# First full version of a graph-attention layer with residual and layer norm, in four hand-synchronised phases: projection and adjacency transpose, exponential tables, masked aggregation, output projection

A Trainium2 kernel in raw Bass, reviewed for correctness before it was run.

## The reference

~~~python
import numpy as np
import jax
import jax.numpy as jnp
def _softmax(x, axis=-1):
    return jax.nn.softmax(x, axis=axis)
def _gelu(x):
    return jax.nn.gelu(x, approximate=True)
def _silu(x):
    return jax.nn.silu(x)
def _sigmoid(x):
    return jax.nn.sigmoid(x)
def _layernorm(x, axis=-1, eps=1e-5):
    m = jnp.mean(x, axis=axis, keepdims=True)
    v = jnp.var(x, axis=axis, keepdims=True)
    return (x - m) / jnp.sqrt(v + eps)
def _scatter_add(tgt, idx, src, axis=0):
    return tgt.at[idx].add(src)
def _segment_sum(src, seg, n):
    return jax.ops.segment_sum(src, seg, n)
kernel_name = 'mk_adj_resnorm_d1_adj_1024_871dae'
def setup_inputs(seed: int = 0):
    np.random.seed(seed)
    _w = jnp.asarray
    def _rec_inputs():
        import jax
        import jax.numpy as jnp
        _gk = jax.random.key(seed)
        x = -0.0002928 + 1 * jax.random.normal(jax.random.fold_in(_gk, 1), (4096, 1024), jnp.float32)
        _a = jax.random.bernoulli(jax.random.fold_in(_gk, 2), 0.00195312, (4096, 4096))
        _af = _a.astype(jnp.float32)
        adj = _af
        return x, adj
    x, adj = _rec_inputs()
    def _L0_gnn_setup():
        import jax, jax.numpy as jnp
        import numpy as np
        N = 4096
        D_IN = 1024
        H = 16
        DH = D_IN // H
        ALPHA = 0.2
        MASK_VAL = -65500.0
        key = jax.random.key(seed)
        ks = jax.random.split(key, 7)
        x = jax.random.normal(ks[0], (N, D_IN), dtype=jnp.float32)
        adj = jax.random.randint(ks[1], (N, N), 0, 2).astype(jnp.float32)
        s = 1.0 / np.sqrt(D_IN)
        W_seq = jax.random.normal(ks[2], (D_IN, D_IN), dtype=jnp.float32) * s
        a1 = jax.random.normal(ks[3], (DH,), dtype=jnp.float32) / np.sqrt(DH)
        a2 = jax.random.normal(ks[4], (DH,), dtype=jnp.float32) / np.sqrt(DH)
        W_out = jax.random.normal(ks[5], (D_IN, D_IN), dtype=jnp.float32) * s
        b_out = jax.random.normal(ks[6], (D_IN,), dtype=jnp.float32) * 0.01
        return {'x': x, 'adj': adj, 'W_seq': W_seq, 'a1': a1, 'a2': a2, 'W_out': W_out, 'b_out': b_out}
    _L0_gnn_all = _L0_gnn_setup()
    _L0_gnn_in = {k: v for k, v in _L0_gnn_all.items() if k in ('W_seq', 'a1', 'a2', 'W_out', 'b_out', )}
    del _L0_gnn_all
    return {
        "x": x,
        "adj": adj,
        "L0_gnn_W_seq": _L0_gnn_in["W_seq"],
        "L0_gnn_a1": _L0_gnn_in["a1"],
        "L0_gnn_a2": _L0_gnn_in["a2"],
        "L0_gnn_W_out": _L0_gnn_in["W_out"],
        "L0_gnn_b_out": _L0_gnn_in["b_out"],
    }
def reference(x, adj, L0_gnn_W_seq, L0_gnn_a1, L0_gnn_a2, L0_gnn_W_out, L0_gnn_b_out):
    import jax
    import jax.numpy as jnp
    def _L0_gnn_ref(x, adj, W_seq, a1, a2, W_out, b_out):
        import jax, jax.numpy as jnp
        import numpy as np
        N = 4096
        D_IN = 1024
        H = 16
        DH = D_IN // H
        ALPHA = 0.2
        MASK_VAL = -65500.0
        seq = (x @ W_seq).reshape(N, H, DH)
        score1 = jnp.einsum('nhd,d->hn', seq, a1)
        score2 = jnp.einsum('nhd,d->hn', seq, a2)
        scores = score1[:, :, None] + score2[:, None, :]
        scores = jax.nn.leaky_relu(scores, negative_slope=ALPHA)
        scores = scores + (1.0 - adj)[None, :, :] * MASK_VAL
        attn = jax.nn.softmax(scores, axis=-1)
        hidden = jnp.einsum('hij,jhd->ihd', attn, seq).reshape(N, D_IN)
        hidden = hidden @ W_out + b_out
        return jax.nn.elu(hidden)
    x = _layernorm(x + _L0_gnn_ref(x, adj, L0_gnn_W_seq, L0_gnn_a1, L0_gnn_a2, L0_gnn_W_out, L0_gnn_b_out), axis=-1)
    return x
_drawn_inputs = setup_inputs
def setup_inputs(seed=0):
    import zlib
    import numpy as np
    out = dict(_drawn_inputs(seed))
    spreads = {}
    factors = {'L0_gnn_b_out': 6.668}
    for name, (base, spread) in spreads.items():
        noise = np.random.default_rng([zlib.crc32(name.encode()), seed]).standard_normal(out[name].shape)
        drawn = base * np.exp(spread * noise) if base else spread * noise
        out[name] = jnp.asarray(drawn.astype(out[name].dtype))
    for name, factor in factors.items():
        out[name] = (out[name] * factor).astype(out[name].dtype)
    return out
~~~

## The kernel

A first version; none has passed the check yet.

The kernel replaces the 4096 × 4096 softmax of each head by a factored form: `exp(leaky(s1+s2))` splits into column factors held in fp16 high/low tables and row factors in `row_ac`. The only per-edge work left is a 0/1 mask telling which edges fall on the negative side. The mask is built partly on VectorE (`is_lt`, then `mult`) and partly on ScalarE as a steep sigmoid, and TensorE sums the tables under the mask and under the plain adjacency. Projection scores come from extra columns of `w`, rows without edges are turned into all-ones rows, and a last phase does `W_out`, ELU, the residual and the layer norm.

~~~python
from contextlib import ExitStack
import concourse.bass as bass
from concourse import mybir
ALU = mybir.AluOpType
ACT = mybir.ActivationFunctionType
AX = mybir.AxisListType
F32 = mybir.dt.float32
F16 = mybir.dt.float16
BF16 = mybir.dt.bfloat16
P = 128
HEADS = 16
ALPHA = 0.2
EPS = 1e-5
LIFT = 256.0
STEP_GAIN = 2.0 ** 60
def gat_layer(nc, x, adj, w_seq, a1, a2, w_out, b_out, out):
    N, D = x.shape
    DH = D // HEADS
    NT = N // P
    KT = D // P
    SEQ = D + 2 * HEADS
    SC = SEQ // 3
    AUG = DH + 1
    HALF = 2 * AUG
    XC = 2 * HALF
    IT = 4
    IB = IT * P
    NB = N // IB
    GJ = 8
    NG = NT // GJ
    JA = 5
    ACCW = XC + HALF
    seq_d = nc.dram_tensor("seq_scratch", (N, SEQ), F32).ap()
    adjT_d = nc.dram_tensor("adjT_scratch", (NT, P, NT * P), BF16).ap()
    table_d = nc.dram_tensor("table_scratch", (HEADS, P, NT * XC), F16).ap()
    s1row_d = nc.dram_tensor("score1_rows_scratch", (HEADS * NT, P), F32).ap()
    hid_d = nc.dram_tensor("hidden_scratch", (N, D), F32).ap()
    outer = ExitStack()
    with outer:
        def keep(name, shape, dt):
            return outer.enter_context(nc.sbuf_tensor(name, shape, dt))
        identf = keep("identf", [P, P], F32)
        identb = keep("identb", [P, P], BF16)
        ones16 = keep("ones16", [HEADS, P], F32)
        row_ac = keep("row_ac", [P, 2, NT, HEADS], F32)
        neg_s2 = keep("neg_s2", [P, NT, HEADS], F32)
        step_bias = keep("step_bias", [P, NT, HEADS], F32)
        project_and_transpose(nc, x, adj, w_seq, a1, a2, seq_d, adjT_d, identf, identb, ones16,
                              N, D, DH, NT, KT, SEQ, SC)
        tables(nc, seq_d, table_d, s1row_d, identf, ones16, row_ac, neg_s2, step_bias,
               N, D, DH, NT, SEQ, AUG, HALF, XC)
        attention(nc, adjT_d, table_d, s1row_d, hid_d, row_ac, neg_s2, step_bias,
                  N, D, DH, NT, AUG, HALF, XC, IT, IB, NB, GJ, NG, JA, ACCW)
        output_layer(nc, x, w_out, b_out, hid_d, out, identf, N, D, NT, KT)
def project_and_transpose(nc, x, adj, w_seq, a1, a2, seq_d, adjT_d, identf, identb, ones16,
                          N, D, DH, NT, KT, SEQ, SC):
    BLK = 8
    NQ = NT // BLK
    with ExitStack() as ctx:
        def sb(name, shape, dt):
            return ctx.enter_context(nc.sbuf_tensor(name, shape, dt))
        def ps(name, shape, dt):
            return ctx.enter_context(nc.psum_tensor(name, shape, dt))
        def sem(name):
            return ctx.enter_context(nc.semaphore(name))
        w = sb("w", [P, KT, SEQ], F32)
        avec = sb("avec", [P, 2, DH], F32)
        wa_tmp = sb("wa_tmp", [P, HEADS, DH], F32)
        xin = sb("xin", [P, 2, D], F32)
        xT = sb("xT", [P, 2, KT, P], F32)
        adj_in = sb("adj_in", [P, 2, N], F32)
        adj_b = sb("adj_b", [P, 2, N], BF16)
        degree = sb("degree", [P, 2], F32)
        no_edge = sb("no_edge", [P, 2], F32)
        adjT = sb("adjT", [P, 2, NT, P], BF16)
        seq = sb("seq", [P, 2, SEQ], F32)
        xT_ps = ps("xT_ps", [P, KT, P], F32)
        adjT_ps = ps("adjT_ps", [P, 2, BLK, P], BF16)
        seq_ps = ps("seq_ps", [P, 3, 512], F32)
        ident_made = sem("ident_made")
        w_in = sem("w_in")
        a_in = sem("a_in")
        wa_mul = sem("wa_mul")
        wa_sum = sem("wa_sum")
        x_in = [sem("x_in0"), sem("x_in1")]
        adj_arrived = [sem("adj_in0"), sem("adj_in1")]
        x_turned = sem("x_turned")
        xT_copied = sem("xT_copied")
        adj_cast = sem("adj_cast")
        no_edge_found = sem("no_edge_found")
        adj_fixed = sem("adj_fixed")
        adj_turned = sem("adj_turned")
        adjT_copied = sem("adjT_copied")
        seq_done = sem("seq_done")
        seq_copied = sem("seq_copied")
        seq_out = [sem("seq_out0"), sem("seq_out1")]
        adjT_out = [sem("adjT_out0"), sem("adjT_out1")]
        block = ctx.enter_context(nc.Block())
        @block.gpsimd
        def _(pool):
            pool.memset(identf[:, :], 0.0).then_inc(ident_made, 1)
            pool.memset(identb[:, :], 0.0).then_inc(ident_made, 1)
            pool.memset(ones16[:, :], 1.0).then_inc(ident_made, 1)
            pool.wait_ge(ident_made, 3)
            for m in (identf, identb):
                pool.affine_select(out=m[:, :], in_=m[:, :], compare_op=ALU.not_equal, fill=1.0,
                                   base=0, pattern=[[-1, P]], channel_multiplier=1).then_inc(ident_made, 1)
        @block.sync
        def _(sp):
            sp.dma_start(avec[:, 0, :], a2.partition_broadcast(P)).then_inc(a_in, 16)
            sp.dma_start(avec[:, 1, :], a1.partition_broadcast(P)).then_inc(a_in, 16)
            for k in range(KT):
                sp.dma_start(w[:, k, 0:D], w_seq[k * P:(k + 1) * P, :]).then_inc(w_in, 16)
            def loads(t, tt, par, first):
                if not first:
                    sp.wait_ge(x_turned, t - 1)
                sp.dma_start(xin[:, par, :], x[bass.ds(t * P, P), :]).then_inc(x_in[par], 16)
                if not first:
                    sp.wait_ge(adj_cast, t - 1)
                sp.dma_start(adj_in[:, par, :], adj[bass.ds(t * P, P), :]).then_inc(adj_arrived[par], 16)
            def stores(t, par):
                sp.wait_ge(seq_copied, t + 1)
                sp.dma_start(seq_d[bass.ds(t * P, P), :], seq[:, par, :]).then_inc(seq_out[par], 16)
                sp.wait_ge(adjT_copied, NQ * (t + 1))
                sp.dma_start(adjT_d[bass.ds(t, 1), :, :].rearrange("o p f -> (o p) f"),
                             adjT[:, par, :, :].rearrange("p j i -> p (j i)")).then_inc(adjT_out[par], 16)
            loads(0, 0, 0, True)
            loads(1, 0, 1, True)
            stores(0, 0)
            with sp.Fori(1, NT // 2) as tt:
                loads(2 * tt, tt, 0, False)
                stores(2 * tt - 1, 1)
                loads(2 * tt + 1, tt, 1, False)
                stores(2 * tt, 0)
            stores(NT - 1, 1)
            for par in range(2):
                sp.wait_ge(seq_out[par], 16 * (NT // 2))
                sp.wait_ge(adjT_out[par], 16 * (NT // 2))
        @block.tensor
        def _(pe):
            pe.wait_ge(ident_made, 5)
            def tile(t, tt, par, first, very_first):
                pe.wait_ge(x_in[par], 16 * (tt + 1))
                if not very_first:
                    pe.wait_ge(xT_copied, t)
                for k in range(KT):
                    mm = pe.transpose(xT_ps[:, k, :], xin[:, par, k * P:(k + 1) * P], identf[:, :])
                mm.then_inc(x_turned, 1)
                pe.wait_ge(adj_fixed, t + 1)
                for q in range(NQ):
                    if not (very_first and q < 2):
                        pe.wait_ge(adjT_copied, NQ * t + q - 1)
                    for b in range(BLK):
                        j = q * BLK + b
                        mm = pe.transpose(adjT_ps[:, q % 2, b, :], adj_b[:, par, j * P:(j + 1) * P], identb[:, :])
                    mm.then_inc(adj_turned, 1)
                if very_first:
                    pe.wait_ge(w_in, 16 * KT)
                    pe.wait_ge(wa_sum, 2 * KT)
                else:
                    pe.wait_ge(seq_copied, t)
                pe.wait_ge(xT_copied, t + 1)
                for k in range(KT):
                    for c in range(3):
                        mm = pe.matmul(seq_ps[:, c, 0:SC], xT[:, par, k, :], w[:, k, c * SC:(c + 1) * SC],
                                       start=(k == 0), stop=(k == KT - 1))
                mm.then_inc(seq_done, 1)
            tile(0, 0, 0, True, True)
            tile(1, 0, 1, True, False)
            with pe.Fori(1, NT // 2) as tt:
                tile(2 * tt, tt, 0, False, False)
                tile(2 * tt + 1, tt, 1, False, False)
        @block.vector
        def _(dve):
            dve.wait_ge(a_in, 32)
            n = 0
            dve.wait_ge(w_in, 16 * KT)
            for k in range(KT):
                for s in range(2):
                    if n:
                        dve.wait_ge(wa_sum, n)
                    dve.tensor_tensor(wa_tmp[:, :, :], w[:, k, 0:D].rearrange("p (h d) -> p h d", h=HEADS),
                                      avec[:, s:s + 1, :].broadcast_to([P, HEADS, DH]), ALU.mult).then_inc(wa_mul, 1)
                    n += 1
                    dve.wait_ge(wa_mul, n)
                    dve.tensor_reduce(w[:, k, D + s * HEADS:D + (s + 1) * HEADS], wa_tmp[:, :, :],
                                      AX.X, ALU.add).then_inc(wa_sum, 1)
            def tile(t, tt, par, first):
                dve.wait_ge(x_turned, t + 1)
                if not first:
                    dve.wait_ge(seq_done, t - 1)
                dve.tensor_copy(xT[:, par, :, :], xT_ps[:, :, :]).then_inc(xT_copied, 1)
                dve.wait_ge(adj_cast, t + 1)
                dve.tensor_scalar(no_edge[:, par:par + 1], degree[:, par:par + 1], 0.0, None,
                                  ALU.is_equal).then_inc(no_edge_found, 1)
                dve.wait_ge(no_edge_found, t + 1)
                dve.tensor_scalar(adj_b[:, par, :], adj_b[:, par, :], no_edge[:, par:par + 1], None,
                                  ALU.max).then_inc(adj_fixed, 1)
                if not first:
                    dve.wait_ge(adjT_out[par], 16 * tt)
                for q in range(NQ):
                    dve.wait_ge(adj_turned, NQ * t + q + 1)
                    dve.tensor_copy(adjT[:, par, q * BLK:(q + 1) * BLK, :],
                                    adjT_ps[:, q % 2, :, :]).then_inc(adjT_copied, 1)
            tile(0, 0, 0, True)
            tile(1, 0, 1, True)
            with dve.Fori(1, NT // 2) as tt:
                tile(2 * tt, tt, 0, False)
                tile(2 * tt + 1, tt, 1, False)
        @block.scalar
        def _(act):
            def cast(t, tt, par, first):
                act.wait_ge(adj_arrived[par], 16 * (tt + 1))
                if not first:
                    act.wait_ge(adj_turned, NQ * (t - 1))
                act.activation(adj_b[:, par, :], adj_in[:, par, :], ACT.Copy,
                               accum_out=degree[:, par:par + 1]).then_inc(adj_cast, 1)
            def evacuate(t, tt, par, first):
                act.wait_ge(seq_done, t + 1)
                if not first:
                    act.wait_ge(seq_out[par], 16 * tt)
                act.copy(seq[:, par, :].rearrange("p (c s) -> p c s", c=3), seq_ps[:, :, 0:SC]).then_inc(seq_copied, 1)
            cast(0, 0, 0, True)
            cast(1, 0, 1, True)
            evacuate(0, 0, 0, True)
            with act.Fori(1, NT // 2) as tt:
                cast(2 * tt, tt, 0, False)
                act.wait_ge(seq_done, 2 * tt)
                act.wait_ge(seq_out[1], 16 * (tt - 1))
                act.copy(seq[:, 1, :].rearrange("p (c s) -> p c s", c=3), seq_ps[:, :, 0:SC]).then_inc(seq_copied, 1)
                cast(2 * tt + 1, tt, 1, False)
                evacuate(2 * tt, tt, 0, False)
            evacuate(NT - 1, NT // 2 - 1, 1, False)
def tables(nc, seq_d, table_d, s1row_d, identf, ones16, row_ac, neg_s2, step_bias,
           N, D, DH, NT, SEQ, AUG, HALF, XC):
    HQ = P // NT
    with ExitStack() as ctx:
        def sb(name, shape, dt):
            return ctx.enter_context(nc.sbuf_tensor(name, shape, dt))
        def ps(name, shape, dt):
            return ctx.enter_context(nc.psum_tensor(name, shape, dt))
        def sem(name):
            return ctx.enter_context(nc.semaphore(name))
        scores = sb("scores", [P, NT, 2, HEADS], F32)
        part_max = sb("part_max", [P, HEADS], F32)
        head_max = sb("head_max", [HEADS, 1], F32)
        diag_max = sb("diag_max", [HEADS, HEADS], F32)
        max_s2 = sb("max_s2", [P, HEADS], F32)
        shifted = sb("shifted", [P, NT, HEADS], F32)
        bound = sb("bound", [P, NT, HEADS], F32)
        powers = sb("powers", [P, 2, NT, HEADS], F32)
        exps = sb("exps", [P, 2, NT, HEADS], F32)
        expo = sb("expo", [P, 2, NT, HEADS], F32)
        s1_flip = sb("s1_flip", [P, HEADS // HQ, P], F32)
        values = sb("values", [P, 2, NT, DH], F32)
        full = sb("full", [P, 2, NT, HALF], F32)
        table = sb("table", [P, 2, NT, XC], F16)
        small_ps = ps("small_ps", [P, P], F32)
        max_ps = ps("max_ps", [P, HEADS], F32)
        s1_ps = ps("s1_ps", [P, HEADS // HQ, P], F32)
        scores_in = sem("scores_in")
        step = sem("step")
        max_turned = sem("max_turned")
        max_spread = sem("max_spread")
        s1_turned = sem("s1_turned")
        s1_copied = sem("s1_copied")
        expo_ready = sem("expo_ready")
        exp_done = sem("exp_done")
        values_in = [sem("values_in0"), sem("values_in1")]
        full_ready = sem("full_ready")
        parts = sem("parts")
        high_ready = sem("high_ready")
        low_ready = sem("low_ready")
        table_out = [sem("table_out0"), sem("table_out1")]
        s1_out = sem("s1_out")
        block = ctx.enter_context(nc.Block())
        seq_v = seq_d.rearrange("(t p) c -> p t c", p=P)
        @block.sync
        def _(sp):
            sp.dma_start(scores[:, :, :, :].rearrange("p t s h -> p t (s h)"), seq_v[:, :, D:SEQ]).then_inc(scores_in, 16)
            for h in range(HEADS):
                par = h % 2
                if h >= 2:
                    sp.wait_ge(parts, 4 * (h - 1))
                sp.dma_start(values[:, par, :, :], seq_v[:, :, h * DH:(h + 1) * DH]).then_inc(values_in[par], 16)
                if h >= 1:
                    sp.wait_ge(low_ready, h)
                    sp.dma_start(table_d[h - 1, :, :], table[:, 1 - par, :, :].rearrange("p t c -> p (t c)")
                                 ).then_inc(table_out[1 - par], 16)
                if h == 0:
                    sp.wait_ge(s1_copied, 1)
                    sp.dma_start(s1row_d.rearrange("(k q) i -> q k i", q=P), s1_flip[:, :, :]).then_inc(s1_out, 16)
            sp.wait_ge(low_ready, HEADS)
            sp.dma_start(table_d[HEADS - 1, :, :], table[:, 1, :, :].rearrange("p t c -> p (t c)")).then_inc(table_out[1], 16)
            sp.wait_ge(table_out[0], 16 * (HEADS // 2))
            sp.wait_ge(table_out[1], 16 * (HEADS // 2))
            sp.wait_ge(s1_out, 16)
        @block.tensor
        def _(pe):
            pe.wait_ge(step, 2)
            pe.transpose(small_ps[0:HEADS, :], part_max[:, :], identf[:, :]).then_inc(max_turned, 1)
            pe.wait_ge(step, 4)
            pe.matmul(max_ps[:, :], ones16[:, :], diag_max[:, :], start=True, stop=True).then_inc(max_spread, 1)
            for k in range(HEADS // HQ):
                mm = pe.transpose(s1_ps[:, k, :], bound[:, :, :].rearrange("p t h -> p (t h)")[:, k * P:(k + 1) * P],
                                  identf[:, :])
            mm.then_inc(s1_turned, 1)
        @block.vector
        def _(dve):
            s2 = scores[:, :, 0, :]
            s1 = scores[:, :, 1, :]
            dve.wait_ge(scores_in, 16)
            dve.tensor_copy(bound[:, :, :].rearrange("p t h -> p (t h)").rearrange("p (h t) -> p t h", h=HEADS),
                            s1).then_inc(step, 1)
            dve.tensor_reduce(part_max[:, :], s2.rearrange("p t h -> p h t"), AX.X, ALU.max).then_inc(step, 1)
            dve.wait_ge(max_turned, 1)
            dve.tensor_reduce(head_max[:, :], small_ps[0:HEADS, :], AX.X, ALU.max).then_inc(step, 1)
            dve.wait_ge(step, 3)
            dve.tensor_scalar(diag_max[:, :], identf[0:HEADS, 0:HEADS], head_max[:, 0:1], None, ALU.mult).then_inc(step, 1)
            dve.tensor_scalar(neg_s2[:, :, :], s2, -1.0, None, ALU.mult).then_inc(step, 1)
            dve.tensor_scalar(step_bias[:, :, :], s2, -STEP_GAIN, None, ALU.mult).then_inc(step, 1)
            dve.wait_ge(max_spread, 1)
            dve.tensor_copy(max_s2[:, :], max_ps[:, :]).then_inc(step, 1)
            dve.wait_ge(s1_turned, 1)
            dve.tensor_copy(s1_flip[:, :, :], s1_ps[:, :, :]).then_inc(s1_copied, 1)
            dve.wait_ge(step, 7)
            m = max_s2[:, None, :].broadcast_to([P, NT, HEADS])
            dve.tensor_tensor(shifted[:, :, :], s2, m, ALU.subtract).then_inc(step, 1)
            dve.tensor_tensor(bound[:, :, :], s1, m, ALU.add).then_inc(step, 1)
            dve.wait_ge(step, 9)
            dve.tensor_scalar(expo[:, 0, :, :], bound[:, :, :], 0.0, 1.0 - ALPHA, ALU.min, ALU.mult).then_inc(expo_ready, 1)
            dve.tensor_scalar(expo[:, 1, :, :], bound[:, :, :], 0.0, ALPHA - 1.0, ALU.max, ALU.mult).then_inc(expo_ready, 1)
            dve.wait_ge(exp_done, 2)
            dve.tensor_scalar(powers[:, :, :, :], exps[:, :, :, :], LIFT, None, ALU.mult).then_inc(step, 1)
            dve.wait_ge(step, 10)
            for h in range(HEADS):
                par = h % 2
                dve.wait_ge(values_in[par], 16 * (h // 2 + 1))
                if h >= 2:
                    dve.wait_ge(high_ready, h - 1)
                    dve.wait_ge(low_ready, h - 1)
                for s in range(2):
                    f = powers[:, s, :, h:h + 1]
                    dve.tensor_tensor(full[:, par, :, s * AUG:s * AUG + DH], values[:, par, :, :],
                                      f.broadcast_to([P, NT, DH]), ALU.mult).then_inc(parts, 1)
                    dve.tensor_copy(full[:, par, :, s * AUG + DH:(s + 1) * AUG], f).then_inc(parts, 1)
                dve.wait_ge(high_ready, h + 1)
                dve.tensor_tensor(table[:, par, :, HALF:XC], full[:, par, :, :], table[:, par, :, 0:HALF],
                                  ALU.subtract).then_inc(low_ready, 1)
        @block.scalar
        def _(act):
            act.wait_ge(step, 9)
            act.activation(exps[:, 0, :, :], shifted[:, :, :], ACT.Exp).then_inc(exp_done, 1)
            act.activation(exps[:, 1, :, :], shifted[:, :, :], ACT.Exp, scale=ALPHA).then_inc(exp_done, 1)
            act.wait_ge(expo_ready, 2)
            act.activation(row_ac[:, :, :, :], expo[:, :, :, :], ACT.Exp)
            for h in range(HEADS):
                par = h % 2
                act.wait_ge(parts, 4 * (h + 1))
                if h >= 2:
                    act.wait_ge(table_out[par], 16 * (h // 2))
                act.copy(table[:, par, :, 0:HALF], full[:, par, :, :]).then_inc(high_ready, 1)
def attention(nc, adjT_d, table_d, s1row_d, hid_d, row_ac, neg_s2, step_bias,
              N, D, DH, NT, AUG, HALF, XC, IT, IB, NB, GJ, NG, JA, ACCW):
    with ExitStack() as ctx:
        def sb(name, shape, dt):
            return ctx.enter_context(nc.sbuf_tensor(name, shape, dt))
        def sem(name):
            return ctx.enter_context(nc.semaphore(name))
        adjT = sb("adjT_blk", [P, 2, IT, NT, P], BF16)
        table = sb("table_h", [P, 2, NT, XC], F16)
        s1 = sb("score1_row", [P, 2, IB], F32)
        below = sb("below", [P, 2, JA, IB], BF16)
        mask = sb("mask", [P, 2, GJ, IB], BF16)
        sums = sb("sums", [P, IT, ACCW], F32)
        mixed = sb("mixed", [P, IT, HALF], F32)
        posit = sb("posit", [P, IT, AUG], F32)
        recip = sb("recip", [P, IT], F32)
        hidden = sb("hidden", [P, 2, IT, D], F32)
        acc = ctx.enter_context(nc.psum_tensor("acc", [P, 2, IT, 512], F32))
        adjT_in = [sem("adjT_in0"), sem("adjT_in1")]
        table_in = [sem("table_in0"), sem("table_in1")]
        s1_in = [sem("s1_in0"), sem("s1_in1")]
        below_ready = sem("below_ready")
        stt_ready = sem("stt_ready")
        mask_ready = sem("mask_ready")
        mask_used = sem("mask_used")
        sums_copied = sem("sums_copied")
        post = sem("post")
        hid_out = [sem("hid_out0"), sem("hid_out1")]
        block = ctx.enter_context(nc.Block())
        adjT_v = adjT_d.rearrange("(b i) p f -> b p i f", i=IT)
        s1_v = s1row_d.rearrange("(h b i) c -> b h (i c)", h=HEADS, i=IT)
        hid_v = hid_d.rearrange("(b i p) d -> b p i d", i=IT, p=P)
        POST = 8
        @block.sync
        def _(sp):
            def load_head(q, b, h, hp, first):
                if not first:
                    sp.wait_ge(mask_used, NG * (q - 1))
                sp.dma_start(table[:, hp, :, :].rearrange("p t c -> p (t c)"),
                             table_d[bass.ds(h, 1), :, :].rearrange("o p f -> (o p) f")).then_inc(table_in[hp], 16)
                sp.dma_start(s1[:, hp, :], s1_v[bass.ds(b, 1), bass.ds(h, 1), :].rearrange("a b c -> (a b c)")
                             .partition_broadcast(P)).then_inc(s1_in[hp], 16)
            def load_adj(b, bp, first):
                if not first:
                    sp.wait_ge(mask_used, NG * HEADS * (b - 1))
                sp.dma_start(adjT[:, bp, :, :, :].rearrange("p i j c -> p i (j c)"),
                             adjT_v[bass.ds(b, 1), :, :, :].rearrange("o p i f -> (o p) i f")).then_inc(adjT_in[bp], 16)
            def store(b, bp):
                sp.wait_ge(post, POST * HEADS * (b + 1))
                sp.dma_start(hid_v[bass.ds(b, 1), :, :, :].rearrange("o p i d -> (o p) i d"),
                             hidden[:, bp, :, :]).then_inc(hid_out[bp], 16)
            def heads(b, first):
                for hp in range(2):
                    load_head(b * HEADS + hp, b, hp, hp, first)
                with sp.Fori(1, HEADS // 2) as hh:
                    for hp in range(2):
                        load_head(b * HEADS + 2 * hh + hp, b, 2 * hh + hp, hp, False)
            load_adj(0, 0, True)
            heads(0, True)
            load_adj(1, 1, True)
            heads(1, False)
            store(0, 0)
            with sp.Fori(1, NB // 2) as bb:
                load_adj(2 * bb, 0, False)
                heads(2 * bb, False)
                store(2 * bb - 1, 1)
                load_adj(2 * bb + 1, 1, False)
                heads(2 * bb + 1, False)
                store(2 * bb, 0)
            store(NB - 1, 1)
            sp.wait_ge(hid_out[0], 16 * (NB // 2))
            sp.wait_ge(hid_out[1], 16 * (NB // 2))
        @block.tensor
        def _(pe):
            def head(q, hp, bp, uses, first):
                pe.wait_ge(table_in[hp], 16 * (uses + 1))
                for g in range(NG):
                    pe.wait_ge(mask_ready, NG * q + g + 1)
                    if g == 0 and not first:
                        pe.wait_ge(sums_copied, q - 1)
                    for jj in range(GJ):
                        j = g * GJ + jj
                        for i in range(IT):
                            pe.matmul(acc[:, hp, i, 0:XC], mask[:, g % 2, jj, i * P:(i + 1) * P], table[:, hp, j, :],
                                      start=(j == 0), stop=(j == NT - 1), skip_group_check=True)
                            mm = pe.matmul(acc[:, hp, i, XC:ACCW].rearrange("p (s c) -> p s c", s=2),
                                           adjT[:, bp, i, j, :],
                                           table[:, hp, j, :].rearrange("p (s c) -> p s c", s=2)[:, :, 0:AUG],
                                           start=False, stop=(j == NT - 1), skip_group_check=True)
                    mm.then_inc(mask_used, 1)
            def blk(b, bb, bp, first):
                pe.wait_ge(adjT_in[bp], 16 * (bb + 1))
                for hp in range(2):
                    head(b * HEADS + hp, hp, bp, b * (HEADS // 2), first)
                with pe.Fori(1, HEADS // 2) as hh:
                    for hp in range(2):
                        head(b * HEADS + 2 * hh + hp, hp, bp, b * (HEADS // 2) + hh, False)
            blk(0, 0, 0, True)
            blk(1, 0, 1, False)
            with pe.Fori(1, NB // 2) as bb:
                blk(2 * bb, bb, 0, False)
                blk(2 * bb + 1, bb, 1, False)
        @block.vector
        def _(dve):
            def masks(q, h, hp, bp, uses, g, first):
                n = NG * q + g
                if not (first and g < 2):
                    dve.wait_ge(mask_used, n - 1)
                for jj in range(JA, GJ):
                    j = g * GJ + jj
                    ins = dve.scalar_tensor_tensor(
                        mask[:, g % 2, jj, :].rearrange("p (i c) -> p i c", i=IT),
                        s1[:, hp, :].rearrange("p (i c) -> p i c", i=IT), neg_s2[:, j, bass.ds(h, 1)],
                        adjT[:, bp, :, j, :], ALU.is_lt, ALU.mult)
                ins.then_inc(stt_ready, 1)
                dve.wait_ge(below_ready, n + 1)
                dve.tensor_tensor(
                    mask[:, g % 2, 0:JA, :].rearrange("p j (i c) -> p j i c", i=IT),
                    below[:, g % 2, :, :].rearrange("p j (i c) -> p j i c", i=IT),
                    adjT[:, bp, :, g * GJ:g * GJ + JA, :].rearrange("p i j c -> p j i c"), ALU.mult).then_inc(mask_ready, 1)
            def combine(q, b, h, bp):
                n = POST * q
                row_a = row_ac[:, 0, bass.ds(b * IT, IT), bass.ds(h, 1)]
                row_c = row_ac[:, 1, bass.ds(b * IT, IT), bass.ds(h, 1)]
                dve.wait_ge(sums_copied, q + 1)
                dve.tensor_tensor(mixed[:, :, :], sums[:, :, 0:HALF], sums[:, :, HALF:XC], ALU.add).then_inc(post, 1)
                dve.tensor_tensor(posit[:, :, :], sums[:, :, XC:XC + AUG], sums[:, :, XC + AUG:ACCW], ALU.add).then_inc(post, 1)
                dve.wait_ge(post, n + 2)
                dve.tensor_tensor(posit[:, :, :], posit[:, :, :], mixed[:, :, 0:AUG], ALU.subtract).then_inc(post, 1)
                dve.tensor_tensor(mixed[:, :, AUG:HALF], mixed[:, :, AUG:HALF],
                                  row_c.broadcast_to([P, IT, AUG]), ALU.mult).then_inc(post, 1)
                dve.wait_ge(post, n + 4)
                dve.tensor_tensor(posit[:, :, :], posit[:, :, :], row_a.broadcast_to([P, IT, AUG]), ALU.mult).then_inc(post, 1)
                dve.wait_ge(post, n + 5)
                dve.tensor_tensor(posit[:, :, :], posit[:, :, :], mixed[:, :, AUG:HALF], ALU.add).then_inc(post, 1)
                dve.wait_ge(post, n + 6)
                dve.reciprocal(recip[:, :], posit[:, :, DH]).then_inc(post, 1)
                dve.wait_ge(post, n + 7)
                dve.tensor_tensor(hidden[:, bp, :, bass.ds(h * DH, DH)], posit[:, :, 0:DH],
                                  recip[:, :, None].broadcast_to([P, IT, DH]), ALU.mult).then_inc(post, 1)
            def head(q, b, h, hp, bp, uses, first, alone):
                dve.wait_ge(s1_in[hp], 16 * (uses + 1))
                for g in range(NG):
                    masks(q, h, hp, bp, uses, g, first)
                    if g == 1 and not alone:
                        combine(q - 1, b, h - 1, bp)
            def blk(b, bb, bp, first, reused):
                dve.wait_ge(adjT_in[bp], 16 * (bb + 1))
                for hp in range(2):
                    if hp == 1 and reused:
                        dve.wait_ge(hid_out[bp], 16 * bb)
                    head(b * HEADS + hp, b, hp, hp, bp, b * (HEADS // 2), first and hp == 0, hp == 0)
                with dve.Fori(1, HEADS // 2) as hh:
                    for hp in range(2):
                        head(b * HEADS + 2 * hh + hp, b, 2 * hh + hp, hp, bp, b * (HEADS // 2) + hh, False, False)
                combine(b * HEADS + HEADS - 1, b, HEADS - 1, bp)
            blk(0, 0, 0, True, False)
            blk(1, 0, 1, False, False)
            with dve.Fori(1, NB // 2) as bb:
                blk(2 * bb, bb, 0, False, True)
                blk(2 * bb + 1, bb, 1, False, True)
        @block.scalar
        def _(act):
            def evacuate(q, hp, first):
                act.wait_ge(mask_used, NG * (q + 1))
                if not first:
                    act.wait_ge(post, POST * (q - 1) + 2)
                act.copy(sums[:, :, :], acc[:, hp, :, 0:ACCW]).then_inc(sums_copied, 1)
            def head(q, h, hp, uses, first, alone, second):
                act.wait_ge(s1_in[hp], 16 * (uses + 1))
                for g in range(NG):
                    if not (first and g < 2):
                        act.wait_ge(mask_ready, NG * q + g - 1)
                    for jj in range(JA):
                        ins = act.activation(below[:, g % 2, jj, :], s1[:, hp, :], ACT.Sigmoid,
                                             bias=step_bias[:, g * GJ + jj, bass.ds(h, 1)], scale=-STEP_GAIN)
                    ins.then_inc(below_ready, 1)
                    if g == 0 and not alone:
                        evacuate(q - 1, 1 - hp, second)
            def blk(b, first):
                for hp in range(2):
                    head(b * HEADS + hp, hp, hp, b * (HEADS // 2), first and hp == 0, hp == 0, first and hp == 1)
                with act.Fori(1, HEADS // 2) as hh:
                    for hp in range(2):
                        head(b * HEADS + 2 * hh + hp, 2 * hh + hp, hp, b * (HEADS // 2) + hh, False, False, False)
                evacuate(b * HEADS + HEADS - 1, 1, False)
            blk(0, True)
            blk(1, False)
            with act.Fori(1, NB // 2) as bb:
                blk(2 * bb, False)
                blk(2 * bb + 1, False)
def output_layer(nc, x, w_out, b_out, hid_d, out, identf, N, D, NT, KT):
    CH = D // 512
    with ExitStack() as ctx:
        def sb(name, shape, dt):
            return ctx.enter_context(nc.sbuf_tensor(name, shape, dt))
        def sem(name):
            return ctx.enter_context(nc.semaphore(name))
        w = sb("w_out_sb", [P, KT, D], F32)
        bias = sb("bias", [P, D], F32)
        hid = sb("hid", [P, 2, D], F32)
        xin = sb("x_res", [P, 2, D], F32)
        hT = sb("hT", [P, 2, KT, P], F32)
        z = sb("z", [P, 2, D], F32)
        neg = sb("neg", [P, 2, D], F32)
        e = sb("e", [P, 2, D], F32)
        y = sb("y", [P, 2, D], F32)
        fin = sb("fin", [P, 2, D], F32)
        pos = sb("pos", [P, 2, D], F32)
        stats = sb("stats", [P, 2, CH, 6], F32)
        mv = sb("mv", [P, 2, 2], F32)
        var = sb("var", [P, 2], F32)
        rstd = sb("rstd", [P, 2], F32)
        hT_ps = ctx.enter_context(nc.psum_tensor("hT_ps", [P, KT, P], F32))
        z_ps = ctx.enter_context(nc.psum_tensor("z_ps", [P, 2, CH, 512], F32))
        half = sb("half", [P, 2], F32)
        w_in = sem("w_out_in")
        b_in = sem("b_in")
        const_made = sem("const_made")
        hid_in = [sem("hid_in0"), sem("hid_in1")]
        x_in = [sem("x_res0"), sem("x_res1")]
        h_turned = sem("h_turned")
        hT_copied = sem("hT_copied")
        z_done = sem("z_done")
        z_ready = sem("z_ready")
        neg_ready = sem("neg_ready")
        exp_ready = sem("exp_ready")
        pos_ready = sem("pos_ready")
        y_ready = sem("y_ready")
        stats_ready = sem("stats_ready")
        mv_ready = sem("mv_ready")
        var_ready = sem("var_ready")
        rstd_ready = sem("rstd_ready")
        fin_ready = sem("fin_ready")
        out_stored = [sem("out0"), sem("out1")]
        block = ctx.enter_context(nc.Block())
        @block.sync
        def _(sp):
            sp.dma_start(bias[:, :], b_out.partition_broadcast(P)).then_inc(b_in, 16)
            for k in range(KT):
                sp.dma_start(w[:, k, :], w_out[k * P:(k + 1) * P, :]).then_inc(w_in, 16)
            def loads(t, par, first):
                if not first:
                    sp.wait_ge(h_turned, t - 1)
                sp.dma_start(hid[:, par, :], hid_d[bass.ds(t * P, P), :]).then_inc(hid_in[par], 16)
                if not first:
                    sp.wait_ge(pos_ready, t - 1)
                sp.dma_start(xin[:, par, :], x[bass.ds(t * P, P), :]).then_inc(x_in[par], 16)
            def store(t, par):
                sp.wait_ge(fin_ready, t + 1)
                sp.dma_start(out[bass.ds(t * P, P), :], fin[:, par, :]).then_inc(out_stored[par], 16)
            loads(0, 0, True)
            loads(1, 1, True)
            with sp.Fori(1, NT // 2) as tt:
                for par in range(2):
                    loads(2 * tt + par, par, False)
                    store(2 * tt + par - 2, par)
            store(NT - 2, 0)
            store(NT - 1, 1)
            sp.wait_ge(out_stored[0], 16 * (NT // 2))
            sp.wait_ge(out_stored[1], 16 * (NT // 2))
        @block.tensor
        def _(pe):
            def turn(t, tt, par, very_first):
                pe.wait_ge(hid_in[par], 16 * (tt + 1))
                if not very_first:
                    pe.wait_ge(hT_copied, t)
                for k in range(KT):
                    mm = pe.transpose(hT_ps[:, k, :], hid[:, par, k * P:(k + 1) * P], identf[:, :])
                mm.then_inc(h_turned, 1)
            def project(t, par, first):
                pe.wait_ge(hT_copied, t + 1)
                if not first:
                    pe.wait_ge(z_ready, t - 1)
                for k in range(KT):
                    for c in range(CH):
                        mm = pe.matmul(z_ps[:, par, c, :], hT[:, par, k, :], w[:, k, c * 512:(c + 1) * 512],
                                       start=(k == 0), stop=(k == KT - 1))
                mm.then_inc(z_done, 1)
            turn(0, 0, 0, True)
            pe.wait_ge(w_in, 16 * KT)
            turn(1, 0, 1, False)
            project(0, 0, True)
            turn(2, 1, 0, False)
            project(1, 1, True)
            turn(3, 1, 1, False)
            project(2, 0, False)
            with pe.Fori(2, NT // 2) as tt:
                turn(2 * tt, tt, 0, False)
                project(2 * tt - 1, 1, False)
                turn(2 * tt + 1, tt, 1, False)
                project(2 * tt, 0, False)
            project(NT - 1, 1, False)
        @block.vector
        def _(dve):
            def copy_hT(t, par, first):
                dve.wait_ge(h_turned, t + 1)
                if not first:
                    dve.wait_ge(z_done, t - 1)
                dve.tensor_copy(hT[:, par, :, :], hT_ps[:, :, :]).then_inc(hT_copied, 1)
            def finish(t, tt, par, first):
                dve.wait_ge(rstd_ready, t + 1)
                if not first:
                    dve.wait_ge(out_stored[par], 16 * tt)
                dve.tensor_scalar(fin[:, par, :], y[:, par, :], mv[:, par, 0:1], rstd[:, par:par + 1],
                                  ALU.subtract, ALU.mult).then_inc(fin_ready, 1)
            def tile(t, tt, par, first, very_first, last):
                if not last:
                    copy_hT(t + 1, 1 - par, very_first)
                dve.wait_ge(z_done, t + 1)
                dve.tensor_tensor(z[:, par, :].rearrange("p (c f) -> p c f", c=CH), z_ps[:, par, :, :],
                                  bias[:, :].rearrange("p (c f) -> p c f", c=CH), ALU.add).then_inc(z_ready, 1)
                dve.wait_ge(z_ready, t + 1)
                dve.tensor_scalar(neg[:, par, :], z[:, par, :], 0.0, None, ALU.min).then_inc(neg_ready, 1)
                dve.wait_ge(x_in[par], 16 * (tt + 1))
                dve.scalar_tensor_tensor(pos[:, par, :], z[:, par, :], 0.0, xin[:, par, :],
                                         ALU.max, ALU.add).then_inc(pos_ready, 1)
                if not very_first:
                    finish(t - 1, tt if par else tt - 1, 1 - par, first)
                dve.wait_ge(exp_ready, t + 1)
                dve.wait_ge(pos_ready, t + 1)
                dve.scalar_tensor_tensor(y[:, par, :], e[:, par, :], -1.0, pos[:, par, :],
                                         ALU.add, ALU.add).then_inc(y_ready, 1)
                dve.wait_ge(y_ready, t + 1)
                for c in range(CH):
                    dve.bn_stats(stats[:, par, c, :], y[:, par, c * 512:(c + 1) * 512]).then_inc(stats_ready, 1)
                dve.drain()
                dve.bn_aggr(mv[:, par, :], stats[:, par, :, :]).then_inc(mv_ready, 1)
                dve.wait_ge(mv_ready, t + 1)
                dve.tensor_scalar(var[:, par:par + 1], mv[:, par, 1:2], EPS, None, ALU.add).then_inc(var_ready, 1)
            dve.wait_ge(b_in, 16)
            copy_hT(0, 0, True)
            tile(0, 0, 0, True, True, False)
            tile(1, 0, 1, True, False, False)
            tile(2, 1, 0, True, False, False)
            tile(3, 1, 1, False, False, False)
            with dve.Fori(2, NT // 2 - 1) as tt:
                tile(2 * tt, tt, 0, False, False, False)
                tile(2 * tt + 1, tt, 1, False, False, False)
            tile(NT - 2, NT // 2 - 1, 0, False, False, False)
            tile(NT - 1, NT // 2 - 1, 1, False, False, True)
            finish(NT - 1, NT // 2 - 1, 1, False)
        @block.scalar
        def _(act):
            def tile(t, par, first):
                act.wait_ge(neg_ready, t + 1)
                if not first:
                    act.wait_ge(y_ready, t - 1)
                act.activation(e[:, par, :], neg[:, par, :], ACT.Exp).then_inc(exp_ready, 1)
            tile(0, 0, True)
            tile(1, 1, True)
            with act.Fori(1, NT // 2) as tt:
                tile(2 * tt, 0, False)
                tile(2 * tt + 1, 1, False)
        @block.gpsimd
        def _(pool):
            pool.memset(half[:, 0:1], -0.5).then_inc(const_made, 1)
            pool.wait_ge(const_made, 1)
            def tile(t, par, first):
                pool.wait_ge(var_ready, t + 1)
                if not first:
                    pool.wait_ge(fin_ready, t - 1)
                pool.tensor_tensor(rstd[:, par:par + 1], var[:, par:par + 1], half[:, 0:1], ALU.pow).then_inc(rstd_ready, 1)
            tile(0, 0, True)
            tile(1, 1, True)
            with pool.Fori(1, NT // 2) as tt:
                tile(2 * tt, 0, False)
                tile(2 * tt + 1, 1, False)
_INS = ["x", "adj", "L0_gnn_W_seq", "L0_gnn_a1", "L0_gnn_a2", "L0_gnn_W_out", "L0_gnn_b_out"]
def kernel(**inputs):
    import numpy as np
    import concourse.bacc as bacc
    from concourse.bass_utils import run_bass_kernel_spmd
    nc = bacc.Bacc("TRN2", target_bir_lowering=False, num_devices=1)
    arrays, args = {}, []
    for name in _INS:
        a = np.ascontiguousarray(inputs[name])
        arrays[f"in_{name}_dram"] = a
        args.append(nc.dram_tensor(f"in_{name}_dram", a.shape, mybir.dt.from_np(a.dtype), kind="ExternalInput").ap())
    shape = inputs["x"].shape
    args.append(nc.dram_tensor("out_0_dram", shape, F32, kind="ExternalOutput").ap())
    gat_layer(nc, *args)
    r = run_bass_kernel_spmd(nc, [arrays], core_ids=[0])
    return r.results[0]["out_0_dram"]
~~~

## The check

The check is the build for the chip, then a run in the instruction-level simulator with its race detector on. The run must end, and the outputs must be finite and agree with the reference within bounds. The ways it can end:

A. it passes
B. a data race: two accesses to the same memory (SBUF, PSUM or DRAM) that nothing orders, a PSUM bank conflict among them
C. a semaphore race: a wait that different increments can meet, or an increment or clear that is not ordered with a wait and can change what the wait sees
D. deadlock or hang: instructions wait on each other for ever, whether the build finds the cycle, the simulator stops, or the run times out
E. NaN or inf turns up in an output or on the way
F. wrong values: finite, but they differ from the reference by more than the check allows
G. a read of memory that was never written or still holds another tile's data, or an access out of bounds
H. the build refuses the kernel: no space, an operand or instruction that the hardware rules do not allow, or a check of the builder such as low-precision accumulation
I. the chip stops the program with an error

## The review, before the run

**Attention PSUM, highest stakes.** `acc` is [P,2,4,512] fp32, all eight banks, one bank per (hp, i).
- The mask matmul at j=0 has `start=True`. The adjacency matmul in columns 260..389 always has `start=False`.
- The Trainium skill's PSUM page says a start clears the written bits of the whole 2 KiB bank. The second group therefore overwrites at j=0 and adds afterwards, on disjoint columns. Safe.
- Reuse: PE waits `sums_copied >= q-1`, so head q-2 has been evacuated. ACT waits `mask_used >= NG*(q+1)`. PE and ACT are always on different banks.

**Attention counts.**
- mask: with n=4q+g, DVE waits `mask_used >= n-1`, so slot n-2 is free. NG=4 is even, so `g % 2` keeps its parity across heads.
- below: ACT waits `mask_ready >= n-1`. Safe.
- `stt_ready` is never waited on. The later `mask_ready` on the same in-order engine covers those writes.
- combine makes 8 increments and POST=8. Its waits are n+2, n+4, n+5, n+6 and n+7. `sums` is rewritten after `POST*(q-1)+2`, when both of its readers are done.
- table and s1 are reloaded at `mask_used >= NG*(q-1)`; adjT at 64(b-1). `uses = 8b+hh` matches eight loads per slot per block.
- hidden: the store waits for 128(b+1) posts. DVE waits `hid_out[bp] >= 16*bb` before the first combine of a reused slot.
- Cycle search: ACT's evacuation of q-1 needs mask group 4q-1, whose `below` is already made. `combine(q-1)` comes after that evacuation. Block ends drain the last head. No cycle found.

**Projection phase.** PSUM takes 2+2+3 banks.
- `xT_ps`, `adjT_ps` and `seq_ps` are guarded by `xT_copied >= t`, `adjT_copied >= 4t+q-1` and `seq_copied >= t`.
- `adj_b` and `degree` are rewritten after `adj_turned >= NQ*(t-1)`.
- Store counts `16*tt` and `16*(tt-1)` agree with parity. Each DMA semaphore has one transfer in flight or is waited on at its full total.

**Tables.** `step` reaches 10 from DVE alone, in order. `bound` is overwritten only after `s1_turned`. `full`, `table` and `values` are guarded by `high_ready`, `low_ready`, `parts >= 4(h-1)` and `table_out`. The small PSUM tensors rely on bank-aligned allocation; otherwise `s1_ps` would straddle banks.

**Output phase.** PE turns tile t+1 before projecting tile t, and DVE copies in that order. `store(t-2)` sits after `loads(t)`, which `finish(t-2)` needs, so there is no cycle. `out_stored` counts match for both parities. `rstd` on Pool waits `fin_ready >= t-1`.

**Space and shapes.** Attention uses about 181 KB per partition with the kept tensors, under the usable 208 KB. The widest DVE pattern has three free dimensions. The s1 row index h·32+t agrees with `"(h b i) c -> b h (i c)"`.

**Numerics.**
- The positive factor is exp(s2-M)·exp(0.8·min(s1+M,0)); the negative one is exp(0.2(s2-M))·exp(-0.8·max(s1+M,0)). Both match leaky ReLU shifted by its row bound.
- Scaled by 256, typical table entries lie well inside fp16 range, and the low half restores about 22 bits.
- Sigmoid arguments reach roughly 5e18, finite in fp32. A zero score gives 0.5, harmless because both branches agree there.
- `posit` subtracts sums over a subset of the same products. The positive edges have the larger factors, so cancellation is mild. Every row has an edge after the `no_edge` fix, so the reciprocal is finite.

**Least trusted.** `dve.drain()` between `bn_stats` and `bn_aggr` is the only same-engine read-after-write ordered without a semaphore; `stats_ready` is counted but never waited on. The PSUM page says a drain waits for the engine to go idle, which suffices if the detector models it. Next come the bf16 × fp16 matmul, the size-1 merges such as `"o p i f -> (o p) i f"`, and semaphore values carried between phases.

A 0.57, B 0.12, C 0.04, D 0.03, E 0.03, F 0.06, G 0.02, H 0.12, I 0.01

Forecast: A

## The result

The version passed the check.

## Why

No earlier try and no run with a part left out is shown. The run says only that nothing failed; the reasons below come from the code.

**Two groups in one PSUM bank.** Each `acc[:, hp, i, :]` is one bank holding columns 0..259 (mask group) and 260..389 (adjacency group).
- Only the mask matmul carries `start=(j == 0)`; the adjacency matmul has `start=False` throughout. The Trainium skill's page on PSUM says a first matmul clears the written bits of the whole bank.
- The mask matmul is issued first and covers 128 partitions, so at j=0 the adjacency matmul finds clear bits and overwrites. Later it adds.
- With the two calls swapped (not run), j=0 would add to the old head's totals and the clear would then make j=1 overwrite them. A chip raises no error for that.

**PE against ACT on `acc`.** PE waits `sums_copied, q - 1` before head q, and ACT evacuates head q-1 from the other `hp`. Their banks never meet. ACT's program order backs this up: it makes group 0 of head q only after it has evacuated head q-2, and PE needs the mask of that group.

**Slots in the attention.**
- With n = 4q+g, `mask_used, n - 1` and `mask_ready, n - 1` free the group n-2. NG = 4 is even, so `g % 2` keeps alternating across heads.
- `load_head` waits `NG * (q - 1)`. The ACT and DVE reads of `s1` precede `mask_ready`, and so also the `mask_used` it leads to.
- Each `combine` makes 8 increments, equal to `POST`. `POST * (q - 1) + 2` covers exactly the two instructions that read `sums`.

**Progress.** ACT evacuates q-1 after making group 0 of head q. PE needs only masks whose `below` precedes that evacuation, so nothing waits in a ring. At a block's end the last evacuation and `combine` run before the next block's masks.

**Numerics.** The positive part is the adjacency total minus the masked total. For a masked edge the ratio of negative to positive term, row factors included, is exp(-0.8·(s1+s2)), which exceeds 1. What is subtracted is thus smaller than what the same edge adds through the negative part, even in a row whose edges are all negative. Rounding left by the subtraction stays small beside the denominator. Rows without edges become all ones through `ALU.max`, so the denominator is positive.

**Between phases.** `row_ac` is written by an activation with no `then_inc`. The next phase reads `row_ac`, `neg_s2` and `step_bias` with no wait on a semaphore that those writes themselves raise. The order can come from the end of the `Block`. It also runs through SP, which waits `low_ready, HEADS` (later than those writes in the order of ACT and DVE) before it issues the loads behind `s1_in`, and both readers wait for `s1_in`. The DRAM scratch is closed by the last `sp.wait_ge` lines of each phase.

**Same-engine reads.** `dve.drain()` stands between `bn_stats` and `bn_aggr`. The other dependent pairs have a semaphore, direct or through another engine, such as `high_ready` for `full`.

**Not settled.** The margin of error is not shown. The printed code does not show where `small_ps`, `max_ps` and `s1_ps` were placed; PE can write `s1_ps` while DVE reads `max_ps`, so a shared bank would have been a conflict. Nor does it show how semaphore values start in each phase.

## On a chip

The Trainium skill's page on ScalarE says `Exp` and `Sigmoid` come from fitted tables with error budgets; how a chip's tables treat sigmoid arguments near 5e18, and how far the result would move, is not shown. The DMA, `dve.drain()` and Pool `ALU.pow` timing on silicon is also open; nothing shown is a run on a chip.

## The review in hindsight

The forecast was right. What decided it was closing the PSUM scheme by the bank-wide clear ("The second group therefore overwrites at j=0 and adds afterwards, on disjoint columns") and then tying each slot to a count with its trip numbers.

One argument was weak. "The positive edges have the larger factors, so cancellation is mild" says nothing of a row whose edges are all negative, and with about eight edges per row such rows are to be expected. The bound that holds is per edge: a masked edge's negative term exceeds the positive term that is subtracted.

The review also left out the hand-over of `row_ac`, whose activation has no `then_inc` of its own, and of `neg_s2` and `step_bias`, which the next phase reads with no wait on the semaphore that their writes raise. It mentioned only semaphore values carried between phases. Its 0.12 for a data race rested mostly on `dve.drain()`, which the run accepted.

## What to carry to other kernels

When two accumulation groups are open at once in the same quadrants of a PSUM bank, check that only the first matmul issued there clears the written bits, that it covers every quadrant the groups write, and that the groups use disjoint columns, since on a chip a slip shows as wrong values and not as an error. For hand-written semaphores, write each wait as "which use of the slot has finished" and test it at the first trip, in the loop and at the block's edge. Where a result is a difference of sums, bound the subtracted part against what remains in the worst row, not a typical one.
